# Rescheduling the seams of the attention loop: last value unit split around a score tile, earlier maxima and inverses, narrower bank waits, and an early first step of the output projection

A Trainium2 kernel in raw Bass, reviewed for correctness before it was run.

## The reference

~~~python
import numpy as np
import jax
import jax.numpy as jnp
def _softmax(x, axis=-1):
    return jax.nn.softmax(x, axis=axis)
def _gelu(x):
    return jax.nn.gelu(x, approximate=True)
def _silu(x):
    return jax.nn.silu(x)
def _sigmoid(x):
    return jax.nn.sigmoid(x)
def _layernorm(x, axis=-1, eps=1e-05):
    m = jnp.mean(x, axis=axis, keepdims=True)
    v = jnp.var(x, axis=axis, keepdims=True)
    return (x - m) / jnp.sqrt(v + eps)
def _scatter_add(tgt, idx, src, axis=0):
    return tgt.at[idx].add(src)
def _segment_sum(src, seg, n):
    return jax.ops.segment_sum(src, seg, n)
kernel_name = 'mk_seq_postln_d1_jaxref_r8_743b20'
def setup_inputs(seed: int=0):
    np.random.seed(seed)
    _w = jnp.asarray
    def _L0_attn_setup():
        import jax, jax.numpy as jnp
        import numpy as np
        B, S, D = (2, 128, 512)
        H, KVH, HD = (32, 8, 128)
        GROUPS = H // KVH
        LAT, LH = (128, 32)
        THETA = 10000.0
        SCALE = 1.0 / float(np.sqrt(HD))
        def _rope_cos_sin(seq_len, head_dim, theta):
            inv_freq = 1.0 / theta ** (jnp.arange(0, head_dim, 2, dtype=jnp.float32) / head_dim)
            t = jnp.arange(seq_len, dtype=jnp.float32)
            freqs = jnp.outer(t, inv_freq)
            emb = jnp.concatenate([freqs, freqs], axis=-1)
            return (jnp.cos(emb), jnp.sin(emb))
        def _rotate_half(x):
            h = x.shape[-1] // 2
            return jnp.concatenate([-x[..., h:], x[..., :h]], axis=-1)
        def _apply_rope(x, cos, sin):
            return x * cos[None, None] + _rotate_half(x) * sin[None, None]
        def _causal_attn(q, k, v, scale):
            s = jnp.einsum('bhqd,bhkd->bhqk', q, k) * scale
            mask = jnp.tril(jnp.ones((q.shape[2], k.shape[2]), dtype=bool))
            s = jnp.where(mask[None, None], s, jnp.finfo(s.dtype).min)
            p = jax.nn.softmax(s, axis=-1)
            return jnp.einsum('bhqk,bhkd->bhqd', p, v)
        key = jax.random.key(seed)
        ks = jax.random.split(key, 9)
        sd = 0.02
        mk = lambda k, shape: jax.random.normal(k, shape, dtype=jnp.float32) * sd
        return {'hidden_states': jax.random.normal(ks[0], (B, S, D), dtype=jnp.float32), 'w_q': mk(ks[1], (D, H * HD)), 'w_k': mk(ks[2], (D, KVH * HD)), 'w_v': mk(ks[3], (D, KVH * HD)), 'w_o': mk(ks[4], (H * HD, D)), 'w_lq': mk(ks[5], (D, LAT)), 'w_lk': mk(ks[6], (LAT, LH * HD)), 'w_lv': mk(ks[7], (D, LH * HD)), 'w_lo': mk(ks[8], (LH * HD, D))}
    _L0_attn_in = _L0_attn_setup()
    def _L0_ffn_setup():
        import jax, jax.numpy as jnp
        import numpy as np
        R = 16
        LORA_ALPHA = 16
        SCALING = LORA_ALPHA / R
        key = jax.random.key(seed)
        kx, kr, ka = jax.random.split(key, 3)
        B, S, D, DO, E = (4, 256, 512, 512, 8)
        x = jax.random.normal(kx, (B, S, D), dtype=jnp.float32)
        bound_r = 1.0 / np.sqrt(D)
        route_w = jax.random.uniform(kr, (E, D), jnp.float32, -bound_r, bound_r)
        bound_a = 1.0 / np.sqrt(D)
        A = jax.random.uniform(ka, (E, R, D), jnp.float32, -bound_a, bound_a)
        kb = jax.random.fold_in(key, 7)
        Bw = jax.random.normal(kb, (E, DO, R), dtype=jnp.float32) * 0.02
        return {'x': x, 'route_w': route_w, 'A': A, 'Bw': Bw}
    _L0_ffn_in = _L0_ffn_setup()
    _d = {'L0_attn_hidden_states': _L0_attn_in['hidden_states'], 'L0_attn_w_q': _L0_attn_in['w_q'], 'L0_attn_w_k': _L0_attn_in['w_k'], 'L0_attn_w_v': _L0_attn_in['w_v'], 'L0_attn_w_o': _L0_attn_in['w_o'], 'L0_attn_w_lq': _L0_attn_in['w_lq'], 'L0_attn_w_lk': _L0_attn_in['w_lk'], 'L0_attn_w_lv': _L0_attn_in['w_lv'], 'L0_attn_w_lo': _L0_attn_in['w_lo'], 'L0_ffn_route_w': _L0_ffn_in['route_w'], 'L0_ffn_A': _L0_ffn_in['A'], 'L0_ffn_Bw': _L0_ffn_in['Bw']}
    _x0 = _d['L0_attn_hidden_states']
    _d['L0_attn_hidden_states'] = jax.random.normal(jax.random.fold_in(jax.random.key(seed), 1), (1, 1024, 512), dtype=_x0.dtype)
    del _x0
    return _d
def reference(L0_attn_hidden_states, L0_attn_w_q, L0_attn_w_k, L0_attn_w_v, L0_attn_w_o, L0_attn_w_lq, L0_attn_w_lk, L0_attn_w_lv, L0_attn_w_lo, L0_ffn_route_w, L0_ffn_A, L0_ffn_Bw):
    def _L0_attn_ref(hidden_states, w_q, w_k, w_v, w_o, w_lq, w_lk, w_lv, w_lo):
        import jax, jax.numpy as jnp
        import numpy as np
        B, S, D = (2, 128, 512)
        H, KVH, HD = (32, 8, 128)
        GROUPS = H // KVH
        LAT, LH = (128, 32)
        THETA = 10000.0
        SCALE = 1.0 / float(np.sqrt(HD))
        def _rope_cos_sin(seq_len, head_dim, theta):
            inv_freq = 1.0 / theta ** (jnp.arange(0, head_dim, 2, dtype=jnp.float32) / head_dim)
            t = jnp.arange(seq_len, dtype=jnp.float32)
            freqs = jnp.outer(t, inv_freq)
            emb = jnp.concatenate([freqs, freqs], axis=-1)
            return (jnp.cos(emb), jnp.sin(emb))
        def _rotate_half(x):
            h = x.shape[-1] // 2
            return jnp.concatenate([-x[..., h:], x[..., :h]], axis=-1)
        def _apply_rope(x, cos, sin):
            return x * cos[None, None] + _rotate_half(x) * sin[None, None]
        def _causal_attn(q, k, v, scale):
            s = jnp.einsum('bhqd,bhkd->bhqk', q, k) * scale
            mask = jnp.tril(jnp.ones((q.shape[2], k.shape[2]), dtype=bool))
            s = jnp.where(mask[None, None], s, jnp.finfo(s.dtype).min)
            p = jax.nn.softmax(s, axis=-1)
            return jnp.einsum('bhqk,bhkd->bhqd', p, v)
        x = hidden_states
        bsz, q_len, _ = x.shape
        q = (x @ w_q).reshape(bsz, q_len, H, HD).transpose(0, 2, 1, 3)
        k = (x @ w_k).reshape(bsz, q_len, KVH, HD).transpose(0, 2, 1, 3)
        v = (x @ w_v).reshape(bsz, q_len, KVH, HD).transpose(0, 2, 1, 3)
        lq = x @ w_lq
        lk = (lq @ w_lk).reshape(bsz, q_len, LH, HD).transpose(0, 2, 1, 3)
        lv = (x @ w_lv).reshape(bsz, q_len, LH, HD).transpose(0, 2, 1, 3)
        cos, sin = _rope_cos_sin(q_len, HD, THETA)
        q = _apply_rope(q, cos, sin)
        k = _apply_rope(k, cos, sin)
        lk = _apply_rope(lk, cos, sin)
        k = jnp.repeat(k, GROUPS, axis=1)
        v = jnp.repeat(v, GROUPS, axis=1)
        attn = _causal_attn(q, k, v, SCALE)
        lat = _causal_attn(q, lk, lv, SCALE)
        attn = attn.transpose(0, 2, 1, 3).reshape(bsz, q_len, H * HD)
        lat = lat.transpose(0, 2, 1, 3).reshape(bsz, q_len, LH * HD)
        return attn @ w_o + lat @ w_lo
    def _L0_ffn_ref(x, route_w, A, Bw):
        import jax, jax.numpy as jnp
        import numpy as np
        R = 16
        LORA_ALPHA = 16
        SCALING = LORA_ALPHA / R
        logits = jnp.einsum('bsd,ed->bse', x, route_w)
        topk_v, topk_idx = jax.lax.top_k(logits, 1)
        E = logits.shape[-1]
        route_weight = jax.nn.one_hot(topk_idx[..., 0], E, dtype=logits.dtype) * topk_v
        h = jnp.einsum('bsd,erd->bser', x, A)
        wh = route_weight[..., None] * h
        out = jnp.einsum('bser,eor->bso', wh, Bw) * SCALING
        return out
    x = L0_attn_hidden_states
    x = _layernorm(x + _L0_attn_ref(x, L0_attn_w_q, L0_attn_w_k, L0_attn_w_v, L0_attn_w_o, L0_attn_w_lq, L0_attn_w_lk, L0_attn_w_lv, L0_attn_w_lo), axis=-1)
    x = _layernorm(x + _L0_ffn_ref(x, L0_ffn_route_w, L0_ffn_A, L0_ffn_Bw), axis=-1)
    return x
_drawn_inputs = setup_inputs
def setup_inputs(seed=0):
    import zlib
    import numpy as np
    out = dict(_drawn_inputs(seed))
    spreads = {}
    factors = {'L0_attn_w_q': 5.613, 'L0_attn_w_k': 5.72, 'L0_attn_w_lq': 8.0, 'L0_attn_w_lk': 8.0}
    for name, (base, spread) in spreads.items():
        noise = np.random.default_rng([zlib.crc32(name.encode()), seed]).standard_normal(out[name].shape)
        drawn = base * np.exp(spread * noise) if base else spread * noise
        out[name] = jnp.asarray(drawn.astype(out[name].dtype))
    for name, factor in factors.items():
        out[name] = (out[name] * factor).astype(out[name].dtype)
    return out
~~~

## The kernel before

This version passed the check below.

Parts that the change does not touch are left out, as marked.

~~~python
from contextlib import ExitStack
import numpy as np
import concourse.bass as bass
from concourse import mybir
P = 128
F32 = mybir.dt.float32
F32R = mybir.dt.float32r
BF16 = mybir.dt.bfloat16
ALU = mybir.AluOpType
ACT = mybir.ActivationFunctionType
AX = mybir.AxisListType
S, D = 1024, 512
H, KVH, HD = 32, 8, 128
E, R = 8, 16
GROUPS = KVH
PAIRS = 2
CT = D // P
ST = S // P
HALF = HD // 2
EPS = 1e-5
MASKED = -1e30
STEPS = 4
TILES = STEPS * ST
CHUNKS = TILES // 2
LONG_BANKS = ((0, 1),)
SHORT_BANK = 2
T_BANKS = (3, 4, 5)
O_BANKS = (6, 7)
O_LAG_LONG = 3
PV_SHORT = 3
PV_SPLIT = True
PV_SHORT_BEFORE = False
ACT_ORDER = 'hoe'
DVE_ORDER = 'lmro'
HL = 0
LL = 1
OL = 0
R_LAG = 3
EARLY = 2
EARLY_E = 2
T_LAG = 3
P_BUFS = 4
RAW_SLOTS = 3
SEED = 1
RAW_COLS = 1024
LOADS = ("q0", "kv", "lv0", "oa0", "ob0", "q1", "lv1", "oa1", "ob1")
POOL_LO = ("q0", "kv", "lv0", "q1", "lv1")
OUT_PARTS = (("ob", 0, 512, 1536), ("oa", 0, 1024, 0), ("ob", 512, 512, 1024))
OUT_AFTER = (CHUNKS - 4, CHUNKS - 3, CHUNKS - 1)
STEP_WEIGHTS = ((2, 0), (2, 512), (2, 1536), (3, 1024))
UNITS = (
    [x for t in range(ST) for x in (("ql", t), ("kv", t))] + [("lv", x) for x in range(ST // 2)],
    [("ql", t) for t in range(ST)] + [("lv", x) for x in range(ST // 2)],
)
ROPES = tuple(sum(k != "lv" for k, _ in u) for u in UNITS)
LN_TILES = ST // 2
ORDER = (4, 3, 5, 2, 6, 1, 7, 0)
OUT_ORDER = tuple(2 * (ORDER[n] // 2) + x for n in (2, 3, 6, 7) for x in range(2))
BANKS = 4
def chunk_after(n):
    return n // 4 * 2 + n % 2, n // ST, ORDER[n % ST] // 2
PV_BEFORE, PV_AFTER, O_SLOT = {}, {}, {}
for _n in range(TILES):
    if _n % 4 == 2 and not PV_SPLIT:
        PV_AFTER.setdefault(_n + 1 + T_LAG, []).append((_n, 0, 2 * (ORDER[_n % ST] // 2) + 2))
        O_SLOT[_n + O_LAG_LONG + T_LAG] = _n
    elif _n % 4 == 2:
        _blocks = 2 * (ORDER[_n % ST] // 2) + 2
        PV_AFTER.setdefault(_n + 1 + T_LAG, []).append((_n, 0, _blocks // 2))
        PV_BEFORE.setdefault(_n + 2 + T_LAG, []).append((_n, _blocks // 2, _blocks))
        O_SLOT[_n + O_LAG_LONG + T_LAG] = _n
    if _n % 4 == 3:
        (PV_BEFORE if PV_SHORT_BEFORE else PV_AFTER).setdefault(_n + PV_SHORT + T_LAG, []).append((_n, 0, 2 * (ORDER[_n % ST] // 2) + 2))
        O_SLOT[_n + PV_SHORT + 1 + T_LAG] = _n
SLOTS = TILES + T_LAG + PV_SHORT + 2
def turned_at(pair, u):
    last = ROPES[pair] + 1
    if R_LAG == 3 and u == last:
        return (u - 3, u - 2)
    return (u - R_LAG,) if R_LAG <= u <= last else ()
# ... lines 81 to 86 left out
UNITS_BEFORE = [sum(len(blocks_of(t)) for t in range(n)) for n in range(TILES + 1)]
T_UNITS = UNITS_BEFORE[-1]
SCORE_BANKS = [(SHORT_BANK,) if n % 2 else LONG_BANKS[n // 2 % len(LONG_BANKS)] for n in range(TILES)]
def last_user(n, bank):
    return max((t for t in range(n) if bank in SCORE_BANKS[t]), default=None)
def block_kernel(nc, xT, x, wlq, wq, wkv, wlk, wlv, wo, cos, sin, route_a, bwT, out):
    with ExitStack() as ctx:
        def sb(name, shape, dt=F32):
            return ctx.enter_context(nc.sbuf_tensor(name, shape, dt))
        def sem(name):
            return ctx.enter_context(nc.semaphore(name))
        ps = ctx.enter_context(nc.psum_tensor("ps", [P, 8, 512], F32))
# ... lines 99 to 135 left out
        raw_in = [sem(f"raw_in{i}") for i in range(RAW_SLOTS)]
        def per_pair(g, pair, n, k):
            return g * (PAIRS * n) + (pair * n + k)
        def rope_base(g, pair, k):
            return g * sum(ROPES) + (pair * ROPES[0] + k)
        def load_landed(eng, g, name):
# ... lines 142 to 154 left out
        def _(sp):
# ... lines 156 to 161 left out
            with sp.Fori(0, GROUPS) as g:
                for pair in range(PAIRS):
                    sp.wait_ge(q["wlk_lo_made"], SEED + per_pair(g, pair, 1, 0))
                    sp.dma_start(wlk_raw[:], wlk[g, pair]).then_inc(q["wlk_in"], 16)
                    for i, name in enumerate(LOADS):
# ... lines 167 to 170 left out
                        if before in POOL_LO:
                            n = POOL_LO.index(before) + 1
                            sp.wait_ge(q["w_lo_pool"], SEED + g * len(POOL_LO) + (n if now else 0))
                        else:
                            n = int(before[-1]) * 3 + (2 if before[:2] == "oa" else 3)
                            sp.wait_ge(q["wo_lo"], SEED + g * (PAIRS * 3) + (n if now else 0))
                        kind = name.rstrip("01")
                        src = {"q": lambda: wq[g, pair], "kv": lambda: wkv[g], "lv": lambda: wlv[g, pair],
                               "oa": lambda: wo[g, pair, 0], "ob": lambda: wo[g, pair, 1]}[kind]()
                        sp.dma_start(raw_of(name), src).then_inc(raw_in[i % RAW_SLOTS], 16)
            sp.wait_ge(q["wo_lo"], SEED + GROUPS * PAIRS * len(OUT_PARTS))
            sp.wait_ge(q["w_lo_pool"], SEED + GROUPS * len(POOL_LO))
            sp.dma_start(raw[:, 0, 0:CT * (E + E * R)], route_a).then_inc(q["ffn_in"], 16)
            sp.dma_start(raw[:, 1, 0:D], bwT).then_inc(q["ffn_in"], 16)
# ... lines 185 to 189 left out
        def _(pe):
            def three(dst, hi_lo_a, hi_lo_b, first, last=False):
                (ah, al), (bh, bl) = hi_lo_a, hi_lo_b
                pe.matmul(dst, ah, bh, start=first, stop=False, skip_group_check=True)
                pe.matmul(dst, ah, bl, start=False, stop=False, skip_group_check=True)
                return pe.matmul(dst, al, bh, start=False, stop=last, skip_group_check=True)
            def x_tile(c, t):
                return [a[:, c, P * t:P * t + P] for a in (x_hi, x_lo)]
            def latent_query():
                pe.wait_ge(q["x_lo_made"], CT)
                pe.wait_ge(q["wlq_lo_made"], 1)
                for n in range(2):
                    for c in range(CT):
                        mm = three(ps[:, 4 + n, :],
                                   [a[:, 0, P * c:P * c + P] for a in (pt_hi, pt_lo)],
                                   [a[:, c, 512 * n:512 * n + 512] for a in (x_hi, x_lo)], c == 0, c == CT - 1)
                    mm.then_inc(q["lq_mm"], 1)
            def unit(g, pair, u):
                kind, t = UNITS[pair][u]
                bank = 4 + u % BANKS
                if u >= BANKS:
                    k0, t0 = UNITS[pair][u - BANKS]
                    if k0 == "ql":
                        n = sum(k != "lv" for k, _ in UNITS[pair][:u - BANKS + 1])
                        pe.wait_ge(q["rope_mul"], rope_base(g, pair, n))
                    elif k0 == "kv":
                        pe.wait_ge(q["v_lo_made"], g * ST + (t0 + 1))
                if kind == "ql":
                    if t == 0:
                        pe.wait_ge(q["w_lo_pool"], SEED + g * len(POOL_LO) + (POOL_LO.index(f"q{pair}") + 1))
                        pe.wait_ge(q["wlk_lo_made"], SEED + per_pair(g, pair, 1, 1))
                    for c in range(CT):
                        three(ps[:, bank, 0:256], x_tile(c, t), [w[:, c, :] for w in q_w], c == 0)
                    three(ps[:, bank, 256:512], [a[:, P * t:P * t + P] for a in (lq_hi, lq_lo)],
                          [wlk_hi[:], wlk_lo[:]], False, True).then_inc(q["ql_mm"], 1)
                elif kind == "kv":
                    if t == 0:
                        pe.wait_ge(q["w_lo_pool"], SEED + g * len(POOL_LO) + (POOL_LO.index("kv") + 1))
                    for c in range(CT):
                        mm = three(ps[:, bank, 0:256], x_tile(c, t), [w[:, c, :] for w in kv_w], c == 0, c == CT - 1)
                    mm.then_inc(q["kv_mm"], 1)
                else:
                    if t == 0:
                        pe.wait_ge(q["w_lo_pool"], SEED + g * len(POOL_LO) + (POOL_LO.index(f"lv{pair}") + 1))
                    for y in range(2):
                        for c in range(CT):
                            mm = three(ps[:, bank, 256 * y:256 * y + 256], x_tile(c, 2 * t + y),
                                       [w[:, c, :] for w in lv_w], c == 0 and y == 0, c == CT - 1 and y == 1)
                    mm.then_inc(q["lv_mm"], 1)
            def turn_roped(g, pair, r):
                pe.wait_ge(q["rope_add"], rope_base(g, pair, r + 1))
                if r == 0:
                    pe.wait_ge(q["out_added"], SEED + per_pair(g, pair, ST, 0))
                else:
                    if r >= 2:
                        pe.wait_ge(q["rope_lo"], rope_base(g, pair, r - 1))
                n = 4 if UNITS[pair][r][0] == "ql" else 1
                for b in range(n):
                    mm = pe.transpose(ps[:, r % 2, P * b:P * b + P], probs[:, r % P_BUFS, P * b:P * b + P], ident[:])
                mm.then_inc(q["rope_t"], 1)
            def scores(g, pair, n):
                i = ORDER[n % ST]
                a, latent = divmod(n // ST, 2)
                if n == 0:
                    pe.wait_ge(q["rope_lo"], rope_base(g, pair, ROPES[pair]))
                keys = (ql_hi[:, 2 + a, :], ql_lo[:, 2 + a, :]) if latent else (k_hi[:], k_lo[:])
                lhs = [w[:, a, P * i:P * i + P] for w in (ql_hi, ql_lo)]
                w = P * (i + 1) // len(SCORE_BANKS[n])
                for x, bank in enumerate(SCORE_BANKS[n]):
                    last = last_user(n, bank)
                    if last is not None:
                        pe.wait_ge(q["exped"], per_pair(g, pair, TILES, last + 1))
                    mm = three(ps[:, bank, 0:w], lhs, [t[:, w * x:w * x + w] for t in keys], True)
                pe.matmul(ps[:, bank, w - P:w], ident_b[:], mask_b[:], start=False, stop=True,
                          skip_group_check=True).then_inc(q["scored"], 1)
            def turn_probs(g, pair, n):
                pe.wait_ge(q["normed"], per_pair(g, pair, TILES, n + 1))
                if n == 0:
                    pe.wait_ge(q["lv_lo_made"], per_pair(g, pair, 4, 4))
                for x, (b0, b1) in enumerate(blocks_of(n)):
                    u = UNITS_BEFORE[n] + x
                    if u >= len(T_BANKS):
                        pe.wait_ge(q["pt_lo_made"], per_pair(g, pair, T_UNITS, u - len(T_BANKS) + 1))
                    for b in range(b0, b1):
                        mm = pe.transpose(ps[:, T_BANKS[u % len(T_BANKS)], P * (b - b0):P * (b - b0) + P],
                                          probs[:, n % P_BUFS, P * b:P * b + P], ident[:])
                    mm.then_inc(q["turned"], 1)
            def with_values(g, pair, n, j0, j1):
                m, step, c = chunk_after(n)
                a, latent = divmod(step, 2)
                last = 2 * c + 1
                half, first, _ = part_of_pt(n)
                if j0 == 0:
                    pe.wait_ge(q["pt_lo_made"], per_pair(g, pair, T_UNITS, UNITS_BEFORE[n + 1]))
                    if m >= len(O_BANKS):
                        pe.wait_ge(q["o_lo_made"], per_pair(g, pair, CHUNKS, m - len(O_BANKS) + 1))
                vals = [w[:, a] for w in (lv_hi, lv_lo)] if latent else [v_hi[:], v_lo[:]]
                for j in range(j0, j1):
                    q0 = P if j == last else 0
                    at = 256 * (first + j)
                    mm = three(ps[:, O_BANKS[m % len(O_BANKS)], 256 * (m % 2) + q0:256 * (m % 2) + 256], [w[:, j, :] for w in vals],
                               [w[:, half, at + q0:at + 256] for w in (pt_hi, pt_lo)], j == 0, j == last)
                if j1 == last + 1:
                    mm.then_inc(q["pv_mm"], 1)
            def outputs(g, pair, y):
                t = OUT_ORDER[y]
                pe.wait_ge(q["o_lo_made"], per_pair(g, pair, CHUNKS, 3 * ST // 2 + y // 2 + 1))
                if y >= 4:
                    pe.wait_ge(q["out_added"], SEED + per_pair(g, pair, ST, y - 3))
                for step in range(STEPS):
                    a, latent = divmod(step, 2)
                    lhs = [w[:, a, P * t:P * t + P] for w in ((ql_hi, ql_lo) if latent else (o_hi, o_lo))]
                    made, at = STEP_WEIGHTS[step]
                    if y == 0:
                        pe.wait_ge(q["wo_lo"], SEED + per_pair(g, pair, len(OUT_PARTS), made))
                    mm = three(ps[:, y % 4, :], lhs, [w[:, 1, at:at + D] for w in (pt_hi, pt_lo)],
                               step == 0, step == STEPS - 1)
                mm.then_inc(q["out_mm"], 1)
            pe.sem_inc(q["pv_mm"], SEED)
            pe.sem_inc(q["out_mm"], SEED)
            latent_query()
            pe.wait_ge(q["lq_lo_made"], 2)
            pe.wait_ge(q["const_made"], 6)
            with pe.Fori(0, GROUPS) as g:
                for pair in range(PAIRS):
                    for u in range(len(UNITS[pair])):
                        if u == len(UNITS[pair]) - 1:
                            for n in range(EARLY):
                                scores(g, pair, n)
                        unit(g, pair, u)
                        for r in turned_at(pair, u):
                            turn_roped(g, pair, r)
                    for k in range(SLOTS):
                        if EARLY <= k < TILES:
                            scores(g, pair, k)
                        for n, j0, j1 in PV_BEFORE.get(k, ()):
                            with_values(g, pair, n, j0, j1)
                        if 0 <= k - T_LAG < TILES:
                            turn_probs(g, pair, k - T_LAG)
                        for n, j0, j1 in PV_AFTER.get(k, ()):
                            with_values(g, pair, n, j0, j1)
                    for y in range(ST):
                        outputs(g, pair, y)
            ra = raw[:, 0, 0:CT * (E + E * R)].rearrange("p (c n) -> p c n", c=CT)
            for t in range(ST + 2):
                if t < ST:
                    pe.wait_ge(q["x1_made"], t + 1)
                    if t >= 2:
                        pe.wait_ge(q["x1T_made"], t - 1)
                    for c in range(CT):
                        mm = pe.transpose(ps[:, t % 2, P * c:P * c + P], acc[:, t, P * c:P * c + P], ident[:])
                    mm.then_inc(q["x1_turned"], 1)
                if t >= 2:
                    if t == 2:
                        pe.wait_ge(q["ffn_in"], 32)
                        pe.wait_ge(q["out_added"], SEED + GROUPS * PAIRS * ST)
                    pe.wait_ge(q["x1T_made"], t - 1)
                    for c in range(CT):
                        mm = pe.matmul(ps[:, 4 + (t - 2) // 2, 256 * (t % 2):256 * (t % 2) + E + E * R],
                                       probs[:].rearrange("p b n -> p (b n)")[:, 512 * ((t - 2) % 6) + P * c:512 * ((t - 2) % 6) + P * c + P],
                                       ra[:, c, :], start=c == 0 and t % 2 == 0, stop=c == CT - 1 and t % 2 == 1,
                                       skip_group_check=True)
                    mm.then_inc(q["logits_mm"], 1)
            for t in range(ST + 1):
                if t < ST:
# ... lines 355 to 358 left out
                if t >= 1:
# ... lines 360 to 362 left out
                    pe.matmul(ps[:, 2 + (t - 1) % 2, :], probs[:, 0, P * ((t - 1) % 2):P * ((t - 1) % 2) + P],
                              raw[:, 1, 0:D], start=True, stop=True).then_inc(q["y_mm"], 1)
        @block.scalar
        def _(act):
# ... lines 367 to 371 left out
            def output_hi(g, pair, n):
                m, step, c = chunk_after(n)
                a, latent = divmod(step, 2)
                act.wait_ge(q["pv_mm"], SEED + per_pair(g, pair, CHUNKS, m + 1))
                hi((ql_hi if latent else o_hi)[:, a, 256 * c:256 * c + 256],
                   ps[:, O_BANKS[m % len(O_BANKS)], 256 * (m % 2):256 * (m % 2) + 256]).then_inc(q["o_hi_made"], 1)
# ... lines 378 to 383 left out
            def probs_hi(g, pair, n):
                half, first, q0 = part_of_pt(n)
                dst = pt_hi[:, half, :].rearrange("p (j n) -> p j n", j=ST)
                for x, (b0, b1) in enumerate(blocks_of(n)):
                    u = UNITS_BEFORE[n] + x
                    act.wait_ge(q["turned"], per_pair(g, pair, T_UNITS, u + 1))
                    hi(dst[:, first + b0:first + b1, q0:q0 + P],
                       ps[:, T_BANKS[u % len(T_BANKS)], 0:P * (b1 - b0)].rearrange("p (j n) -> p j n", n=P)
                       ).then_inc(q["pt_hi_made"], 1)
            def exponentials(g, pair, n):
                act.wait_ge(q["maxed"], per_pair(g, pair, TILES, n + 1))
                if n >= P_BUFS:
                    act.wait_ge(q["turned"], per_pair(g, pair, T_UNITS, UNITS_BEFORE[n - P_BUFS + 1]))
                dst = probs[:, n % P_BUFS, 0:P * (ORDER[n % ST] + 1)]
                nc.scalar.activation(dst.rearrange("p (b n) -> p b n", b=len(SCORE_BANKS[n])), scores_of(n), ACT.Exp,
                                     bias=neg_max[:, n % 4:n % 4 + 1], scale=1.0,
                                     accum_out=row_sum[:, n % 4:n % 4 + 1]).then_inc(q["exped"], 1)
            xraw = acc[:].rearrange("p t n -> p (t n)").rearrange("p (c n) -> p c n", c=CT)
            act.wait_ge(q["wlq_in"], 16)
# ... lines 403 to 409 left out
            with act.Fori(0, GROUPS) as g:
                for pair in range(PAIRS):
                    act.wait_ge(q["pv_mm"], SEED + per_pair(g, pair, CHUNKS, 0))
                    act.wait_ge(q["wlk_in"], g * 32 + 16 * (pair + 1))
                    weights_hi(g, f"q{pair}")
                    hi(wlk_hi[:], wlk_raw[:]).then_inc(q["wlk_hi_made"], 1)
                    if pair == 0:
                        weights_hi(g, "kv")
                    act.wait_ge(q["out_mm"], SEED + per_pair(g, pair, ST, 0))
                    weights_hi(g, f"lv{pair}")
                    for u in range(len(UNITS[pair])):
                        if u == len(UNITS[pair]) - 1:
                            for n in range(EARLY_E):
                                exponentials(g, pair, n)
                        if u < len(UNITS[pair]):
                            kind, t = UNITS[pair][u]
                            bank = 4 + u % BANKS
                            if kind == "kv":
                                act.wait_ge(q["rope_mul"], rope_base(g, pair, u + 1))
                                hi(v_hi[:, t, :], ps[:, bank, P:2 * P]).then_inc(q["v_hi_made"], 1)
                            if kind == "lv":
                                act.wait_ge(q["lv_mm"], per_pair(g, pair, 4, t + 1))
                                hi(lv_hi[:, :, 2 * t:2 * t + 2, :].rearrange("p a t d -> p t a d"),
                                   ps[:, bank, :].rearrange("p (t a d) -> p t a d", t=2, a=2)).then_inc(q["lv_hi_made"], 1)
                        r = u - R_LAG
                        if 0 <= r < ROPES[pair]:
                            kind, t = UNITS[pair][r]
                            act.wait_ge(q["rope_t"], rope_base(g, pair, r + 1))
                            if kind == "ql":
                                hi(ql_hi[:, :, P * t:P * t + P],
                                   ps[:, r % 2, :].rearrange("p (a n) -> p a n", a=4)).then_inc(q["rope_hi"], 1)
                            else:
                                hi(k_hi[:, P * t:P * t + P], ps[:, r % 2, 0:P]).then_inc(q["rope_hi"], 1)
                    for k in range(SLOTS):
                        for op in ACT_ORDER:
                            if op == "o" and k in O_SLOT:
                                output_hi(g, pair, O_SLOT[k])
                            if op == "h" and 0 <= k - T_LAG - HL < TILES:
                                probs_hi(g, pair, k - T_LAG - HL)
                            if op == "e" and EARLY_E <= k < TILES:
                                exponentials(g, pair, k)
            def roots(signal, made):
# ... lines 452 to 471 left out
        def _(pool):
# ... lines 473 to 492 left out
            with pool.Fori(0, GROUPS) as g:
                for pair in range(PAIRS):
                    weights_lo(g, f"q{pair}")
                    pool.wait_ge(q["wlk_hi_made"], per_pair(g, pair, 1, 1))
                    nc.gpsimd.tensor_tensor(wlk_lo[:], wlk_raw[:], wlk_hi[:], ALU.subtract).then_inc(q["wlk_lo_made"], 1)
                    if pair == 0:
                        weights_lo(g, "kv")
                    weights_lo(g, f"lv{pair}")
                    for r in range(ROPES[pair]):
                        n = 4 * P if UNITS[pair][r][0] == "ql" else P
                        b = probs[:, r % P_BUFS, :]
                        pool.wait_ge(q["rope_mul"], rope_base(g, pair, r + 1))
                        nc.gpsimd.tensor_tensor(b[:, 0:n], b[:, 0:n], b[:, 512:512 + n], ALU.add).then_inc(q["rope_add"], 1)
                    for k in range(TILES):
                        w = P * (ORDER[k % ST] + 1)
                        b = probs[:, k % P_BUFS, 0:w]
                        pool.wait_ge(q["inverted"], per_pair(g, pair, TILES, k + 1))
                        nc.gpsimd.tensor_tensor(b, b, inv_sum[:, k % 4:k % 4 + 1].to_broadcast([P, w]),
                                                ALU.mult).then_inc(q["normed"], 1)
        @block.vector
        def _(dve):
            def lo(dst, src, h):
                return nc.vector.tensor_tensor(dst, src, h, ALU.subtract)
            dve.sem_inc(q["wo_lo"], SEED)
            dve.sem_inc(q["out_added"], SEED)
            xraw = acc[:].rearrange("p t n -> p (t n)").rearrange("p (c n) -> p c n", c=CT)
            dve.wait_ge(q["wlq_hi_made"], 1)
            lo(pt_lo[:, 0, 0:512], probs[:, 0, 0:512], pt_hi[:, 0, 0:512]).then_inc(q["wlq_lo_made"], 1)
            for c in range(CT):
                dve.wait_ge(q["x_hi_made"], c + 1)
                lo(x_lo[:, c, :], xraw[:, c, :], x_hi[:, c, :]).then_inc(q["x_lo_made"], 1)
            for n in range(2):
                dve.wait_ge(q["lq_hi_made"], n + 1)
                lo(lq_lo[:, 512 * n:512 * n + 512], ps[:, 4 + n, :], lq_hi[:, 512 * n:512 * n + 512]
                   ).then_inc(q["lq_lo_made"], 1)
            dve.wait_ge(q["tab_in"], 32)
            dve.wait_ge(q["res_in"], 16)
            def rope(g, pair, r):
                kind, t = UNITS[pair][r]
                if kind == "ql":
                    n = sum(k == "ql" for k, _ in UNITS[pair][:r + 1])
                    dve.wait_ge(q["ql_mm"], per_pair(g, pair, ST, n))
                else:
                    dve.wait_ge(q["kv_mm"], g * ST + (t + 1))
                h = 4 if kind == "ql" else 1
                src = ps[:, 4 + r % BANKS, 0:P * h].rearrange("p (h f d) -> p h f d", h=h, f=2)
                b = probs[:, r % P_BUFS, :]
                with_cos = b[:, 0:P * h].rearrange("p (h f d) -> p (h f) d", h=h, f=2)
                with_sin = b[:, 512:512 + P * h].rearrange("p (h f d) -> p h f d", h=h, f=2)
                c_t, s_t = cos_sb[:, t:t + 1, :], sin_sb[:, t:t + 1, :]
                nc.vector.tensor_tensor(with_cos, src.rearrange("p h f d -> p (h f) d"),
                                        c_t.to_broadcast([P, 2 * h, HALF]), ALU.mult)
                nc.vector.scalar_tensor_tensor(out=with_sin[:, :, 0, :], in0=src[:, :, 1, :], scalar=-1.0,
                                               in1=s_t.to_broadcast([P, h, HALF]), op0=ALU.mult, op1=ALU.mult)
                nc.vector.tensor_tensor(with_sin[:, :, 1, :], src[:, :, 0, :],
                                        s_t.to_broadcast([P, h, HALF]), ALU.mult).then_inc(q["rope_mul"], 1)
            def probs_lo(g, pair, n):
                half, first, q0 = part_of_pt(n)
                h, l = (w[:, half, :].rearrange("p (j n) -> p j n", j=ST) for w in (pt_hi, pt_lo))
                for x, (b0, b1) in enumerate(blocks_of(n)):
                    u = UNITS_BEFORE[n] + x
                    dve.wait_ge(q["pt_hi_made"], per_pair(g, pair, T_UNITS, u + 1))
                    lo(l[:, first + b0:first + b1, q0:q0 + P],
                       ps[:, T_BANKS[u % len(T_BANKS)], 0:P * (b1 - b0)].rearrange("p (j n) -> p j n", n=P),
                       h[:, first + b0:first + b1, q0:q0 + P]).then_inc(q["pt_lo_made"], 1)
            def row_max(g, pair, n):
                dve.wait_ge(q["scored"], per_pair(g, pair, TILES, n + 1))
                nc.vector.tensor_reduce(neg_max[:, n % 4:n % 4 + 1], scores_of(n), AX.XY, ALU.max,
                                        negate=True).then_inc(q["maxed"], 1)
            def inverse(g, pair, n):
                dve.wait_ge(q["exped"], per_pair(g, pair, TILES, n + 1))
                nc.vector.reciprocal(inv_sum[:, n % 4:n % 4 + 1], row_sum[:, n % 4:n % 4 + 1]
                                     ).then_inc(q["inverted"], 1)
            def output_lo(g, pair, n):
                m, step, c = chunk_after(n)
                a, latent = divmod(step, 2)
                h, l = (w[:, a, 256 * c:256 * c + 256] for w in ((ql_hi, ql_lo) if latent else (o_hi, o_lo)))
                dve.wait_ge(q["o_hi_made"], per_pair(g, pair, CHUNKS, m + 1))
                lo(l, ps[:, O_BANKS[m % len(O_BANKS)], 256 * (m % 2):256 * (m % 2) + 256], h).then_inc(q["o_lo_made"], 1)
                if m in OUT_AFTER:
                    part = OUT_AFTER.index(m)
                    src, h, l = output_weights(part, pair)
                    dve.wait_ge(q["wo_hi"], per_pair(g, pair, len(OUT_PARTS), part + 1))
                    lo(l, src, h).then_inc(q["wo_lo"], 1)
            with dve.Fori(0, GROUPS) as g:
                for pair in range(PAIRS):
                    for u in range(len(UNITS[pair]) + 1):
                        if u < ROPES[pair]:
                            rope(g, pair, u)
                        if u == len(UNITS[pair]):
                            for n in range(EARLY):
                                row_max(g, pair, n)
                        if 0 <= u - 1 < len(UNITS[pair]):
                            kind, t = UNITS[pair][u - 1]
                            bank = 4 + (u - 1) % BANKS
                            if kind == "kv":
                                dve.wait_ge(q["v_hi_made"], g * ST + (t + 1))
                                lo(v_lo[:, t, :], ps[:, bank, P:2 * P], v_hi[:, t, :]).then_inc(q["v_lo_made"], 1)
                            if kind == "lv":
                                dve.wait_ge(q["lv_hi_made"], per_pair(g, pair, 4, t + 1))
                                lo(lv_lo[:, :, 2 * t:2 * t + 2, :].rearrange("p a t d -> p t a d"),
                                   ps[:, bank, :].rearrange("p (t a d) -> p t a d", t=2, a=2),
                                   lv_hi[:, :, 2 * t:2 * t + 2, :].rearrange("p a t d -> p t a d")
                                   ).then_inc(q["lv_lo_made"], 1)
                        r = u - 3
                        if 0 <= r < ROPES[pair]:
                            kind, t = UNITS[pair][r]
                            dve.wait_ge(q["rope_hi"], rope_base(g, pair, r + 1))
                            if kind == "ql":
                                lo(ql_lo[:, :, P * t:P * t + P], ps[:, r % 2, :].rearrange("p (a n) -> p a n", a=4),
                                   ql_hi[:, :, P * t:P * t + P]).then_inc(q["rope_lo"], 1)
                            else:
                                lo(k_lo[:, P * t:P * t + P], ps[:, r % 2, 0:P], k_hi[:, P * t:P * t + P]
                                   ).then_inc(q["rope_lo"], 1)
                    for k in range(SLOTS):
                        for op in DVE_ORDER:
                            if op == "l" and 0 <= k - T_LAG - LL < TILES:
                                probs_lo(g, pair, k - T_LAG - LL)
                            if op == "m" and EARLY <= k < TILES:
                                row_max(g, pair, k)
                            if op == "r" and 0 <= k - 1 < TILES:
                                inverse(g, pair, k - 1)
                            if op == "o" and k - OL in O_SLOT:
                                output_lo(g, pair, O_SLOT[k - OL])
                    for y, t in enumerate(OUT_ORDER):
                        dve.wait_ge(q["out_mm"], SEED + per_pair(g, pair, ST, y + 1))
                        nc.vector.tensor_tensor(acc[:, t, :], ps[:, y % 4, :], acc[:, t, :], ALU.add
                                                ).then_inc(q["out_added"], 1)
            def link(name, count, ins):
                count[0] += 1
                ins.then_inc(q[name], 1)
                dve.wait_ge(q[name], count[0])
            def moments(name, count, t):
                link(name, count, nc.vector.bn_stats(stats[:, t, 0:6], acc[:, t, :]))
# ... lines 627 to 630 left out
            def inverse_root(name, count, half, signal):
                ts = slice(LN_TILES * half, LN_TILES * (half + 1))
                dve.wait_ge(q[signal], half + 1)
                link(name, count, nc.vector.reciprocal(rstd[:, ts], root[:, ts]))
                link(name, count, nc.vector.tensor_tensor(newton[:, ts], rstd[:, ts], rstd[:, ts], ALU.mult))
# ... lines 636 to 642 left out
            def normalize(t):
                return nc.vector.tensor_scalar(acc[:, t, :], acc[:, t, :], stats[:, t, 6:7], rstd[:, t:t + 1],
                                               ALU.subtract, ALU.mult)
            dve.wait_ge(q["out_added"], SEED + GROUPS * PAIRS * ST)
            ln = [0]
            for half in range(2):
# ... lines 649 to 651 left out
            for half in range(2):
                inverse_root("ln_chain", ln, half, "root_made")
                for t in range(LN_TILES * half, LN_TILES * (half + 1)):
                    normalize(t).then_inc(q["x1_made"], 1)
            def step(ins):
                chain[0] += 1
                ins.then_inc(q["route_chain"], 1)
                dve.wait_ge(q["route_chain"], chain[0])
            chain = [0]
            dve.wait_ge(q["logits_mm"], ST)
            mix = ps[:, 4:8, :].rearrange("p b (y n) -> p (b y) n", y=2)
            logits, equal, ranked, first, weight = (route[:, i] for i in range(5))
# ... lines 664 to 675 left out
            for half in range(2):
                for t in range(LN_TILES * half, LN_TILES * (half + 1)):
                    dve.wait_ge(q["y_mm"], t + 1)
                    nc.vector.tensor_tensor(acc[:, t, :], ps[:, 2 + t % 2, :], acc[:, t, :], ALU.add
                                            ).then_inc(q["y_added"], 1)
                    dve.wait_ge(q["y_added"], t + 1)
                    moments("ln2_chain", ln2, t)
                var_eps(half, "ve2_made")
# ... lines 684 to 692 left out
def kernel(**inputs):
# ... lines 694 to 719 left out
    args = [nc.dram_tensor(k, v.shape, F32, kind="ExternalInput").ap() for k, v in arrays.items()]
    out = nc.dram_tensor("out", (S, D), F32, kind="ExternalOutput").ap()
# ... lines 722 to 725 left out
~~~

## The change

The change fills tensor-engine idle time at both ends of each head pair's attention loop. At the start, a third score tile goes between the two halves of the last `lv` unit. Row maxima and inverses for the first tiles move ahead of the last value split, and the first transposes wait only for the PSUM bank they reuse. At the end, step 2 of the output projection for three row tiles starts as soon as their score banks are free, using output weights prepared one chunk earlier, and the remaining steps accumulate onto it later.

~~~diff
--- before.py
+++ after.py
@@ -37,17 +37,22 @@
 OL = 0
 R_LAG = 3
 EARLY = 2
 EARLY_E = 2
+EARLY_R = 2
+MID = 1
+FIRST_STEP = 2
+FIRST_AT = 5
 T_LAG = 3
+HEAD = {TILES - 2 + T_LAG: (0, 1), TILES + T_LAG: (2,)}
 P_BUFS = 4
 RAW_SLOTS = 3
 SEED = 1
 RAW_COLS = 1024
 LOADS = ("q0", "kv", "lv0", "oa0", "ob0", "q1", "lv1", "oa1", "ob1")
 POOL_LO = ("q0", "kv", "lv0", "q1", "lv1")
 OUT_PARTS = (("ob", 0, 512, 1536), ("oa", 0, 1024, 0), ("ob", 512, 512, 1024))
-OUT_AFTER = (CHUNKS - 4, CHUNKS - 3, CHUNKS - 1)
+OUT_AFTER = (CHUNKS - FIRST_AT, CHUNKS - 3, CHUNKS - 1)
 STEP_WEIGHTS = ((2, 0), (2, 512), (2, 1536), (3, 1024))
 UNITS = (
     [x for t in range(ST) for x in (("ql", t), ("kv", t))] + [("lv", x) for x in range(ST // 2)],
     [("ql", t) for t in range(ST)] + [("lv", x) for x in range(ST // 2)],
@@ -203,12 +208,12 @@
                         mm = three(ps[:, 4 + n, :],
                                    [a[:, 0, P * c:P * c + P] for a in (pt_hi, pt_lo)],
                                    [a[:, c, 512 * n:512 * n + 512] for a in (x_hi, x_lo)], c == 0, c == CT - 1)
                     mm.then_inc(q["lq_mm"], 1)
-            def unit(g, pair, u):
+            def unit(g, pair, u, rows=(0, 1)):
                 kind, t = UNITS[pair][u]
                 bank = 4 + u % BANKS
-                if u >= BANKS:
+                if u >= BANKS and rows[0] == 0:
                     k0, t0 = UNITS[pair][u - BANKS]
                     if k0 == "ql":
                         n = sum(k != "lv" for k, _ in UNITS[pair][:u - BANKS + 1])
                         pe.wait_ge(q["rope_mul"], rope_base(g, pair, n))
@@ -230,13 +235,14 @@
                     mm.then_inc(q["kv_mm"], 1)
                 else:
                     if t == 0:
                         pe.wait_ge(q["w_lo_pool"], SEED + g * len(POOL_LO) + (POOL_LO.index(f"lv{pair}") + 1))
-                    for y in range(2):
+                    for y in rows:
                         for c in range(CT):
                             mm = three(ps[:, bank, 256 * y:256 * y + 256], x_tile(c, 2 * t + y),
                                        [w[:, c, :] for w in lv_w], c == 0 and y == 0, c == CT - 1 and y == 1)
-                    mm.then_inc(q["lv_mm"], 1)
+                    if y == 1:
+                        mm.then_inc(q["lv_mm"], 1)
             def turn_roped(g, pair, r):
                 pe.wait_ge(q["rope_add"], rope_base(g, pair, r + 1))
                 if r == 0:
                     pe.wait_ge(q["out_added"], SEED + per_pair(g, pair, ST, 0))
@@ -263,14 +269,14 @@
                 pe.matmul(ps[:, bank, w - P:w], ident_b[:], mask_b[:], start=False, stop=True,
                           skip_group_check=True).then_inc(q["scored"], 1)
             def turn_probs(g, pair, n):
                 pe.wait_ge(q["normed"], per_pair(g, pair, TILES, n + 1))
-                if n == 0:
-                    pe.wait_ge(q["lv_lo_made"], per_pair(g, pair, 4, 4))
                 for x, (b0, b1) in enumerate(blocks_of(n)):
                     u = UNITS_BEFORE[n] + x
                     if u >= len(T_BANKS):
                         pe.wait_ge(q["pt_lo_made"], per_pair(g, pair, T_UNITS, u - len(T_BANKS) + 1))
+                    elif T_BANKS[u] >= 4:
+                        pe.wait_ge(q["lv_lo_made"], per_pair(g, pair, 4, T_BANKS[u] - 3))
                     for b in range(b0, b1):
                         mm = pe.transpose(ps[:, T_BANKS[u % len(T_BANKS)], P * (b - b0):P * (b - b0) + P],
                                           probs[:, n % P_BUFS, P * b:P * b + P], ident[:])
                     mm.then_inc(q["turned"], 1)
@@ -280,8 +286,10 @@
                 last = 2 * c + 1
                 half, first, _ = part_of_pt(n)
                 if j0 == 0:
                     pe.wait_ge(q["pt_lo_made"], per_pair(g, pair, T_UNITS, UNITS_BEFORE[n + 1]))
+                    if m == 0:
+                        pe.wait_ge(q["lv_lo_made"], per_pair(g, pair, 4, 4))
                     if m >= len(O_BANKS):
                         pe.wait_ge(q["o_lo_made"], per_pair(g, pair, CHUNKS, m - len(O_BANKS) + 1))
                 vals = [w[:, a] for w in (lv_hi, lv_lo)] if latent else [v_hi[:], v_lo[:]]
                 for j in range(j0, j1):
@@ -290,22 +298,29 @@
                     mm = three(ps[:, O_BANKS[m % len(O_BANKS)], 256 * (m % 2) + q0:256 * (m % 2) + 256], [w[:, j, :] for w in vals],
                                [w[:, half, at + q0:at + 256] for w in (pt_hi, pt_lo)], j == 0, j == last)
                 if j1 == last + 1:
                     mm.then_inc(q["pv_mm"], 1)
-            def outputs(g, pair, y):
+            def outputs(g, pair, y, head=False):
                 t = OUT_ORDER[y]
-                pe.wait_ge(q["o_lo_made"], per_pair(g, pair, CHUNKS, 3 * ST // 2 + y // 2 + 1))
+                early = y < sum(map(len, HEAD.values()))
+                if head:
+                    pe.wait_ge(q["exped"], per_pair(g, pair, TILES, TILES - (y < 2)))
+                    pe.wait_ge(q["wo_lo"], SEED + per_pair(g, pair, len(OUT_PARTS), 1))
+                    pe.wait_ge(q["o_lo_made"], per_pair(g, pair, CHUNKS, (FIRST_STEP + 1) * ST // 2))
+                else:
+                    pe.wait_ge(q["o_lo_made"], per_pair(g, pair, CHUNKS, 3 * ST // 2 + y // 2 + 1))
                 if y >= 4:
                     pe.wait_ge(q["out_added"], SEED + per_pair(g, pair, ST, y - 3))
-                for step in range(STEPS):
+                for step in (FIRST_STEP,) if head else (0, 1, 3) if early else (2, 0, 1, 3):
                     a, latent = divmod(step, 2)
                     lhs = [w[:, a, P * t:P * t + P] for w in ((ql_hi, ql_lo) if latent else (o_hi, o_lo))]
                     made, at = STEP_WEIGHTS[step]
-                    if y == 0:
+                    if y == 0 and not head:
                         pe.wait_ge(q["wo_lo"], SEED + per_pair(g, pair, len(OUT_PARTS), made))
                     mm = three(ps[:, y % 4, :], lhs, [w[:, 1, at:at + D] for w in (pt_hi, pt_lo)],
-                               step == 0, step == STEPS - 1)
-                mm.then_inc(q["out_mm"], 1)
+                               step == FIRST_STEP, step == STEPS - 1)
+                if not head:
+                    mm.then_inc(q["out_mm"], 1)
             pe.sem_inc(q["pv_mm"], SEED)
             pe.sem_inc(q["out_mm"], SEED)
             latent_query()
             pe.wait_ge(q["lq_lo_made"], 2)
@@ -315,14 +330,21 @@
                     for u in range(len(UNITS[pair])):
                         if u == len(UNITS[pair]) - 1:
                             for n in range(EARLY):
                                 scores(g, pair, n)
-                        unit(g, pair, u)
+                            unit(g, pair, u, rows=(0,))
+                            for n in range(EARLY, EARLY + MID):
+                                scores(g, pair, n)
+                            unit(g, pair, u, rows=(1,))
+                        else:
+                            unit(g, pair, u)
                         for r in turned_at(pair, u):
                             turn_roped(g, pair, r)
                     for k in range(SLOTS):
-                        if EARLY <= k < TILES:
+                        if EARLY + MID <= k < TILES:
                             scores(g, pair, k)
+                        for y in HEAD.get(k, ()):
+                            outputs(g, pair, y, head=True)
                         for n, j0, j1 in PV_BEFORE.get(k, ()):
                             with_values(g, pair, n, j0, j1)
                         if 0 <= k - T_LAG < TILES:
                             turn_probs(g, pair, k - T_LAG)
@@ -430,10 +452,9 @@
                             if kind == "lv":
                                 act.wait_ge(q["lv_mm"], per_pair(g, pair, 4, t + 1))
                                 hi(lv_hi[:, :, 2 * t:2 * t + 2, :].rearrange("p a t d -> p t a d"),
                                    ps[:, bank, :].rearrange("p (t a d) -> p t a d", t=2, a=2)).then_inc(q["lv_hi_made"], 1)
-                        r = u - R_LAG
-                        if 0 <= r < ROPES[pair]:
+                        for r in turned_at(pair, u):
                             kind, t = UNITS[pair][r]
                             act.wait_ge(q["rope_t"], rope_base(g, pair, r + 1))
                             if kind == "ql":
                                 hi(ql_hi[:, :, P * t:P * t + P],
@@ -545,8 +566,29 @@
                 nc.vector.scalar_tensor_tensor(out=with_sin[:, :, 0, :], in0=src[:, :, 1, :], scalar=-1.0,
                                                in1=s_t.to_broadcast([P, h, HALF]), op0=ALU.mult, op1=ALU.mult)
                 nc.vector.tensor_tensor(with_sin[:, :, 1, :], src[:, :, 0, :],
                                         s_t.to_broadcast([P, h, HALF]), ALU.mult).then_inc(q["rope_mul"], 1)
+            def values_lo(g, pair, u):
+                kind, t = UNITS[pair][u]
+                bank = 4 + u % BANKS
+                if kind == "kv":
+                    dve.wait_ge(q["v_hi_made"], g * ST + (t + 1))
+                    lo(v_lo[:, t, :], ps[:, bank, P:2 * P], v_hi[:, t, :]).then_inc(q["v_lo_made"], 1)
+                if kind == "lv":
+                    dve.wait_ge(q["lv_hi_made"], per_pair(g, pair, 4, t + 1))
+                    lo(lv_lo[:, :, 2 * t:2 * t + 2, :].rearrange("p a t d -> p t a d"),
+                       ps[:, bank, :].rearrange("p (t a d) -> p t a d", t=2, a=2),
+                       lv_hi[:, :, 2 * t:2 * t + 2, :].rearrange("p a t d -> p t a d")
+                       ).then_inc(q["lv_lo_made"], 1)
+            def rope_lo(g, pair, r):
+                kind, t = UNITS[pair][r]
+                dve.wait_ge(q["rope_hi"], rope_base(g, pair, r + 1))
+                if kind == "ql":
+                    lo(ql_lo[:, :, P * t:P * t + P], ps[:, r % 2, :].rearrange("p (a n) -> p a n", a=4),
+                       ql_hi[:, :, P * t:P * t + P]).then_inc(q["rope_lo"], 1)
+                else:
+                    lo(k_lo[:, P * t:P * t + P], ps[:, r % 2, 0:P], k_hi[:, P * t:P * t + P]
+                       ).then_inc(q["rope_lo"], 1)
             def probs_lo(g, pair, n):
                 half, first, q0 = part_of_pt(n)
                 h, l = (w[:, half, :].rearrange("p (j n) -> p j n", j=ST) for w in (pt_hi, pt_lo))
                 for x, (b0, b1) in enumerate(blocks_of(n)):
@@ -576,42 +618,26 @@
                     lo(l, src, h).then_inc(q["wo_lo"], 1)
             with dve.Fori(0, GROUPS) as g:
                 for pair in range(PAIRS):
                     for u in range(len(UNITS[pair]) + 1):
+                        if u == len(UNITS[pair]):
+                            for n in range(EARLY + MID):
+                                row_max(g, pair, n)
+                            for n in range(EARLY_R):
+                                inverse(g, pair, n)
+                        if u >= 1:
+                            values_lo(g, pair, u - 1)
                         if u < ROPES[pair]:
                             rope(g, pair, u)
-                        if u == len(UNITS[pair]):
-                            for n in range(EARLY):
-                                row_max(g, pair, n)
-                        if 0 <= u - 1 < len(UNITS[pair]):
-                            kind, t = UNITS[pair][u - 1]
-                            bank = 4 + (u - 1) % BANKS
-                            if kind == "kv":
-                                dve.wait_ge(q["v_hi_made"], g * ST + (t + 1))
-                                lo(v_lo[:, t, :], ps[:, bank, P:2 * P], v_hi[:, t, :]).then_inc(q["v_lo_made"], 1)
-                            if kind == "lv":
-                                dve.wait_ge(q["lv_hi_made"], per_pair(g, pair, 4, t + 1))
-                                lo(lv_lo[:, :, 2 * t:2 * t + 2, :].rearrange("p a t d -> p t a d"),
-                                   ps[:, bank, :].rearrange("p (t a d) -> p t a d", t=2, a=2),
-                                   lv_hi[:, :, 2 * t:2 * t + 2, :].rearrange("p a t d -> p t a d")
-                                   ).then_inc(q["lv_lo_made"], 1)
-                        r = u - 3
-                        if 0 <= r < ROPES[pair]:
-                            kind, t = UNITS[pair][r]
-                            dve.wait_ge(q["rope_hi"], rope_base(g, pair, r + 1))
-                            if kind == "ql":
-                                lo(ql_lo[:, :, P * t:P * t + P], ps[:, r % 2, :].rearrange("p (a n) -> p a n", a=4),
-                                   ql_hi[:, :, P * t:P * t + P]).then_inc(q["rope_lo"], 1)
-                            else:
-                                lo(k_lo[:, P * t:P * t + P], ps[:, r % 2, 0:P], k_hi[:, P * t:P * t + P]
-                                   ).then_inc(q["rope_lo"], 1)
+                        for r in turned_at(pair, u):
+                            rope_lo(g, pair, r)
                     for k in range(SLOTS):
                         for op in DVE_ORDER:
                             if op == "l" and 0 <= k - T_LAG - LL < TILES:
                                 probs_lo(g, pair, k - T_LAG - LL)
-                            if op == "m" and EARLY <= k < TILES:
+                            if op == "m" and EARLY + MID <= k < TILES:
                                 row_max(g, pair, k)
-                            if op == "r" and 0 <= k - 1 < TILES:
+                            if op == "r" and EARLY_R <= k - 1 < TILES:
                                 inverse(g, pair, k - 1)
                             if op == "o" and k - OL in O_SLOT:
                                 output_lo(g, pair, O_SLOT[k - OL])
                     for y, t in enumerate(OUT_ORDER):
~~~

## The check

The check is the build for the chip, then a run in the instruction-level simulator with its race detector on. The run must end, and the outputs must be finite and agree with the reference within bounds. The ways it can end:

A. it passes
B. a data race: two accesses to the same memory (SBUF, PSUM or DRAM) that nothing orders, a PSUM bank conflict among them
C. a semaphore race: a wait that different increments can meet, or an increment or clear that is not ordered with a wait and can change what the wait sees
D. deadlock or hang: instructions wait on each other for ever, whether the build finds the cycle, the simulator stops, or the run times out
E. NaN or inf turns up in an output or on the way
F. wrong values: finite, but they differ from the reference by more than the check allows
G. a read of memory that was never written or still holds another tile's data, or an access out of bounds
H. the build refuses the kernel: no space, an operand or instruction that the hardware rules do not allow, or a check of the builder such as low-precision accumulation
I. the chip stops the program with an error

## The review, before the run

Constants: TILES=32, CHUNKS=16, SLOTS=40. `UNITS` holds 20 and 12 entries and `ROPES`=(16, 8). `HEAD`={33:(0,1), 35:(2,)} and `OUT_AFTER`=(11,13,15).

**Split `lv` unit.** `rows=(0,)` takes the bank-reuse wait and `rows=(1,)` skips it. Start is set only at y=0, c=0, and stop and the `lv_mm` increment come only at y=1, so there is still one increment per unit. `scores(2)` in between uses banks 0 and 1, while this unit is in bank 7, so its written-bits survive.

**Cycle at the seam.** PE `scores(2)` waits `exped`≥1. ACT runs exponentials 0 and 1 before its last `lv` copy, needing `maxed` 1 and 2. DVE gives those before `row_max(2)` blocks on `scored` 3. `inverse(0)` and `inverse(1)` need `exped` 2, and `values_lo` of the last unit needs `lv_hi_made` 4, after `lv_mm` 4. Nothing closes a cycle.
- The slot loop resumes with tile 3 for scores and maxima and tile 2 for inverses, so nothing is repeated or skipped.
- The four-deep `neg_max`, `row_sum` and `inv_sum` slots stay ordered through `exped` and `turned`.

**DVE reorder.** `values_lo(u-1)` needs ACT's unit u-1, which needs `rope(u-1)` from the previous DVE trip. `rope(u)` needs PE unit u. Before it, PE's `turn_roped(u-4)` needs the `rope_lo` of u-6, already done. At u=17 (pair 0) and u=9 (pair 1), `turned_at` gives two ropes on PE, ACT and DVE alike. The second transpose waits for the `rope_lo` two ropes back, so banks 0 and 1 are free, and totals stay 16 and 8.

**Narrowed wait in `turn_probs`.** The first three units use banks 3, 4, 5. Bank 3 last held outputs, covered by the `out_added` wait in `turn_roped`. Banks 4 and 5 held `lv` 0 and 1, and the waits are `lv_lo_made` 1 and 2. Banks 6 and 7 and the `lv` values are covered by the new wait for 4 at m=0, the first PV issue (k=6, before m=1 at k=9). If `lv_w` lies in the `pt` buffers, `probs_hi(0)` still follows ACT's own wait for `lv_mm` 4.

**Early outputs.** Heads 0 and 1 use banks 0 and 1, last held by tile 30, and wait `exped` 31. Head 2 uses bank 2, last held by tile 31, and waits 32. Each exponential follows its row maximum, so both readers are done. Bank 3, still a transpose bank, is not used early.
- Step 2 chunks are m=8..11, matching `o_lo_made` 12.
- Step 2 weights sit at column 1536, written by part 0, so `wo_lo` 1 suffices.
- `step == FIRST_STEP` starts each bank; steps 0, 1, 3 accumulate later with no other writer of banks 0–2 between. Outputs 3–7 run (2,0,1,3). `out_mm` rises only in the non-head call, eight per pair.
- All head producers finish by DVE slot 30 or ACT slot 31. Those need PE only up to slot 31, before the heads at 33 and 35.

**Weights after m=11 instead of m=12: the place to trust least,** because `part_of_pt` is not shown. The schedule of the passing version fixes the layout. Chunk 14 fills eight blocks and is live while parts 0 and 1 go into half 1, so it is in half 0. Chunks 13 and 15 overlap it, so they are in half 1. The old part 0 and part 1 writes force chunk 13 into columns 0–1023 and chunk 15 into 1024–1535. Chunk 12 has six blocks and is live with chunk 13, so it cannot fit in half 1. Columns 1536–2047 are therefore free once chunk 11 is consumed, and ACT has waited `pv_mm` for that. The `ob` load depends only on earlier raw slots.

**Numerics.** Only the fp32 summation order of the four steps changes. Shapes and dtypes do not.

Chances: A 88, B 4, C 1, D 3, E 0.5, F 2, G 0.5, H 1, I 0.

Forecast: A

## The result

The version passed the check.

## Which parts matter

Each of these was run through the same check:

- the change without its part at lines 267 to 284 (from `if n == 0:`) of the kernel before: passed the check
- the change without its part at lines 549 to 613 (from `def probs_lo(g, pair, n):`) of the kernel before: passed the check

## Why

The passing run found no race, hang or wrong value in the moved work. The printed lines show what orders it.

**The split `lv` unit.** On the tensor engine the last trip runs `scores(0)`, `scores(1)`, the `rows=(0,)` half, `scores(2)`, then the `rows=(1,)` half.
- `scores(2)` waits for `exped` 1. ACT issues exponentials 0 and 1 before its wait for `lv_mm` 4.
- DVE issues `row_max` 0 and 1 before `row_max(2)`, and `values_lo` of the last unit after all of them. No wait points at something later in a closed circle.
- Had DVE put `values_lo` of the last unit first, it would wait for `lv_hi_made` 4. ACT reaches that only after `exponentials(0)`, which needs `maxed` 1 from a line now behind the DVE wait. That would hang (not run).
- `c == 0 and y == 0` leaves one start for the bank, and `if y == 1:` leaves one `lv_mm` increment per unit.

**Narrowed transpose wait.** `lv` units 0 to 3 use banks 4 to 7 in both pairs (u=16..19 and u=8..11). `T_BANKS[u] - 3` gives waits of 1 and 2 for banks 4 and 5. Bank 3 is covered by the `out_added` wait in `turn_roped`. The first value product waits for `lv_lo_made` 4 at `if m == 0:`. The version with the old wait back in this part also passed, so the narrowing is a scheduling choice.

**DVE order.** The version with the old DVE order also passed, although PE still issued tile 2 early. With it, `row_max(2)` comes at slot 2 and `inverse(0)` at slot 1. Each tile is still handled once. In the new form, the start points `EARLY + MID` and `EARLY_R <= k - 1` match what ran before the slots. A mismatch would repeat or skip an increment and shift the later waits on that semaphore (not run).

**Early step 2.** Heads run at slots 33 (outputs 0, 1) and 35 (output 2).
- Banks 0 and 1 last held tile 30 and bank 2 tile 31. `TILES - (y < 2)` waits for `exped` 31 or 32, and each exponential follows its row maximum.
- Later transposes use banks 3 to 5 and value products 6 and 7, so nothing disturbs the open sums. `step == FIRST_STEP` gives one start per output.
- Leaving the start at step 0 would discard step 2 for all eight row tiles, since step 2 is now issued before step 0 in each, and give wrong values (not run).
- A head at slot 30 would hang (not run). PE would wait for `exped` 31 there. ACT reaches `exponentials(30)` only after `probs_hi(27)` in its slot 30, and that needs `turn_probs(27)`, which PE issues after the head in the same slot.

**Weights one chunk earlier.** Part 0 goes into half 1, columns 1536 to 2047, after chunk 11 instead of 12. Chunk 12 is read only at PE slots 30 and 31, so it must lie elsewhere.
- The old schedule implies that it does. Chunk 14 fills a half (eight blocks of 256) and was live while part 0 was written, so it is in half 0.
- Chunk 13 overlaps chunk 14 in time, so it is in half 1. Chunk 12 needs 1536 columns and chunk 13 needs 1024, so they cannot share a half.
- `o_lo_made` 12 and `wo_lo` 1 then cover both operands of step 2.

**Not settled.** `part_of_pt` is left out above, so the layout is inferred from the earlier passing schedule and from this pass. No run isolates the heads, the moved weight part, the split unit or the ACT change. Whether any of this saves time is not shown.

## On a chip

The pass does not show that three sums left open in banks 0 to 2 survive on silicon while transposes and value products run in banks 3 to 7. The Trainium skill's page "PSUM — Partial Sum Buffer" supports it, since a start clears written-bits only in its own bank and quadrants, but no chip run is shown. Any gain in time is likewise unmeasured.

## The review in hindsight

The forecast was right. The step that decided it was deriving the layout behind the earlier weight write: "Chunk 12 has six blocks and is live with chunk 13, so it cannot fit in half 1." That turned the least trusted place into a counted argument. The seam was also closed properly, with the DVE, ACT and PE orders laid side by side.

One line holds only for the instructions that raise the awaited semaphores themselves: "All head producers finish by DVE slot 30 or ACT slot 31." The head for output 2 waits for `exped` 32, which needs `row_max(31)` at DVE slot 31. In `DVE_ORDER` that follows `probs_lo(27)`, which needs PE slot 30. The next sentence, that the producers need PE only up to slot 31, still holds, so the conclusion is unaffected.

The review did not separate what the pass needs from what is only scheduling. The runs with a part put back show that the narrowed wait and the new DVE order are each dispensable.

## What to carry to other kernels

When work moves across the seam of a hand-synchronised loop, write each engine's order at the seam side by side and check that every wait points only at work its producer reaches before any wait back. Check that the loop behind starts exactly where the moved work stopped. When a sum is started early, check the bank's last reader, the single start flag and every other writer of that bank until the sum is finished. When a buffer is overwritten earlier, place every piece still live by size and lifetime.
